# A change to a kernel

A Trainium2 kernel in raw Bass for eight cores. Each change is traced through the code before it is run; then its result is given, and at the end why.

## The inputs

From the reference program:

~~~python
kernel_name = 'mk_macaron_d1_jaxref_1024_bb3f45'
def setup_inputs(seed: int = 0):
    np.random.seed(seed)
    _w = jnp.asarray
    def _L0_attn_setup():
        import jax, jax.numpy as jnp
        import numpy as np
        B, S, E, H = (4, 4096, 1024, 16)
        D = E // H
        def _xavier(key, out_f, in_f):
            lim = float(np.sqrt(6.0 / (in_f + out_f)))
            return jax.random.uniform(key, (out_f, in_f), jnp.float32, -lim, lim)
        def _feature_map(t):
            return jax.nn.elu(t) + 1.0
        key = jax.random.key(seed)
        ks = jax.random.split(key, 9)
        x = jax.random.normal(ks[0], (B, S, E), jnp.float32)
        Wq = _xavier(ks[1], E, E)
        Wk = _xavier(ks[2], E, E)
        Wv = _xavier(ks[3], E, E)
        Wo = _xavier(ks[4], E, E)
        bq = jnp.zeros((E,), jnp.float32)
        bk = jnp.zeros((E,), jnp.float32)
        bv = jnp.zeros((E,), jnp.float32)
        bo = jnp.zeros((E,), jnp.float32)
        return {'x': x, 'Wq': Wq, 'bq': bq, 'Wk': Wk, 'bk': bk, 'Wv': Wv, 'bv': bv, 'Wo': Wo, 'bo': bo}
    _L0_attn_in = _L0_attn_setup()
    def _L0_ffn_setup():
        import jax, jax.numpy as jnp
        import numpy as np
        DIM = 1024
        MOE_HID = 512
        SHARED_HID = 2048
        N_EXPERTS = 16
        TOP_K = 2
        NORM_TOPK_PROB = True
        key = jax.random.key(seed)
        ks = jax.random.split(key, 9)
        s = 0.02
        x = jax.random.normal(ks[0], (2, 1024, DIM), dtype=jnp.float32)
        Wg = jax.random.normal(ks[1], (N_EXPERTS, DIM), dtype=jnp.float32) * s
        We_gate = jax.random.normal(ks[2], (N_EXPERTS, MOE_HID, DIM), dtype=jnp.float32) * s
        We_up = jax.random.normal(ks[3], (N_EXPERTS, MOE_HID, DIM), dtype=jnp.float32) * s
        We_down = jax.random.normal(ks[4], (N_EXPERTS, DIM, MOE_HID), dtype=jnp.float32) * s
        Ws_gate = jax.random.normal(ks[5], (SHARED_HID, DIM), dtype=jnp.float32) * s
        Ws_up = jax.random.normal(ks[6], (SHARED_HID, DIM), dtype=jnp.float32) * s
        Ws_down = jax.random.normal(ks[7], (DIM, SHARED_HID), dtype=jnp.float32) * s
        Wsg = jax.random.normal(ks[8], (1, DIM), dtype=jnp.float32) * s
        return {'x': x, 'Wg': Wg, 'We_gate': We_gate, 'We_up': We_up, 'We_down': We_down, 'Ws_gate': Ws_gate, 'Ws_up': Ws_up, 'Ws_down': Ws_down, 'Wsg': Wsg}
    _L0_ffn_in = _L0_ffn_setup()
    _d = {
        "L0_attn_x": _L0_attn_in["x"],
        "L0_attn_Wq": _L0_attn_in["Wq"],
        "L0_attn_bq": _L0_attn_in["bq"],
        "L0_attn_Wk": _L0_attn_in["Wk"],
        "L0_attn_bk": _L0_attn_in["bk"],
        "L0_attn_Wv": _L0_attn_in["Wv"],
        "L0_attn_bv": _L0_attn_in["bv"],
        "L0_attn_Wo": _L0_attn_in["Wo"],
        "L0_attn_bo": _L0_attn_in["bo"],
        "L0_ffn_Wg": _L0_ffn_in["Wg"],
        "L0_ffn_We_gate": _L0_ffn_in["We_gate"],
        "L0_ffn_We_up": _L0_ffn_in["We_up"],
        "L0_ffn_We_down": _L0_ffn_in["We_down"],
        "L0_ffn_Ws_gate": _L0_ffn_in["Ws_gate"],
        "L0_ffn_Ws_up": _L0_ffn_in["Ws_up"],
        "L0_ffn_Ws_down": _L0_ffn_in["Ws_down"],
        "L0_ffn_Wsg": _L0_ffn_in["Wsg"],
    }
    _x0 = _d["L0_attn_x"]
    _d["L0_attn_x"] = jax.random.normal(jax.random.fold_in(jax.random.key(seed), 1), (8, 2048, 1024), dtype=_x0.dtype)
    del _x0
    return _d
~~~

## The kernel

This version passes the check below. Parts that the changes do not touch are left out, as marked.

~~~python
import numpy as np
from contextlib import ExitStack
import concourse.bass as bass
import concourse.mybir as mybir
from concourse.bass_utils import run_bass_kernel_spmd
F32 = mybir.dt.float32
BF16 = mybir.dt.bfloat16
I32 = mybir.dt.int32
AF = mybir.ActivationFunctionType
ALU = mybir.AluOpType
AX = mybir.AxisListType
D = 1024
T = 2048
KC = D // 128
NCH = T // 128
# ... lines 16 to 34 left out
def build():
# ... lines 36 to 54 left out
    x1_d = nc.dram_tensor("x1_d", [T, D], F32)
    x2_d = nc.dram_tensor("x2_d", [T, D], F32)
    R1 = 16512
    R2 = R1 + 65536
    W3 = R2 + 32768
    SS = W3 + 73728
    WK = SS + 16384
    def at(name, off, shape, dtype=F32):
        return nc.alloc_sbuf_tensor_at(name, shape, dtype, offset=off)
    hsh = at("hsh", R1, [128, 16, T], BF16)
    xnTa = at("xnTa", R1, [128, KC, T], BF16)
    xn_tok = at("xn_tok", R1 + 32768, [128, NCH, D], BF16)
# ... lines 67 to 69 left out
    wgt = [at(f"wgt{l}", W3 + 24576 * l, [128, 4096], BF16) for l in range(LANES)]
    wup = [at(f"wup{l}", W3 + 24576 * l + 8192, [128, 4096], BF16) for l in range(LANES)]
    wdn = [at(f"wdn{l}", W3 + 24576 * l + 16384, [128, 4096], BF16) for l in range(LANES)]
    xin6 = [at(f"xin6_{i}", W3 + 49152 + 4096 * i, [128, D]) for i in range(6)]
    wv = at("wv", W3, [128, KC, D], BF16)
    wq = at("wq", W3 + 16384, [128, KC, D], BF16)
    bkb = at("bkb", W3 + 32768, [128, D])
    bvb = at("bvb", W3 + 36864, [128, D])
    Kacc = at("Kacc", W3 + 40960, [128, D])
    bob = at("bob", W3 + 45056, [128, D])
# ... lines 80 to 86 stand in the diff
    ss = [at(f"ss{i}", SS + 4096 * i, [128, 2048], BF16) for i in range(4)]
    wk = at("wk", SS, [128, KC, D], BF16)
    ysb = [at(f"ysb{i}", WK + 4096 * i, [128, D]) for i in range(2)]
    hT = [at(f"hT{i}", WK + 8192 + 1024 * i, [128, 512], BF16) for i in range(2)]
    ht = at("ht", WK + 10240, [128, 512], BF16)
    sg = at("sg", WK + 11264, [128, 512], BF16)
    xgT = [at(f"xgT{i}", WK + 12288 + 2048 * i, [128, KC, 128], BF16) for i in range(2)]
    xg = [at(f"xg{i}", WK + 16384 + 2048 * i, [128, D], BF16) for i in range(2)]
    ssg = at("ssg", WK + 20480, [128, 512], BF16)
    zt = at("zt", WK + 16384, [128, D], BF16)
    rL = at("rL", WK, [128, 17 * 16])
    rA = at("rA", WK + 1088, [128, 256])
    rB = at("rB", WK + 2112, [128, 256])
    oh1 = at("oh1", WK + 3136, [128, 256])
    oh2 = at("oh2", WK + 4160, [128, 256])
    rM = at("rM", WK + 5184, [128, 272], BF16)
    rk = at("rk", WK + 5728, [128, 272])
    rT = at("rT", WK + 6816, [128, 256])
    cmp = at("cmp", WK + 7840, [128, 768])
    m1 = at("m1", WK + 10912, [128, 16])
    m2 = at("m2", WK + 10976, [128, 16])
    mx = at("mx", WK + 11040, [128, 16])
    nb = at("nb", WK + 11104, [128, 16])
    be = at("be", WK + 11168, [128, 16])
    bs = at("bs", WK + 11232, [128, 16])
    eb = at("eb", WK + 11296, [128, 48])
    same = at("same", WK + 11488, [128, 48])
    posf = at("posf", WK + 11680, [128, 32])
    xn1 = [at(f"xn1_{i}", WK + 2048 * i, [128, D], BF16) for i in range(2)]
    kshi = at("kshi", WK, [128, D], BF16)
    kslo = at("kslo", WK + 2048, [128, D], BF16)
    kt = [at(f"kt{i}", WK + 4096 + 2048 * i, [128, 512]) for i in range(2)]
    kr = [at(f"kr{i}", WK + 8192 + 1024 * i, [128, 512], BF16) for i in range(2)]
    ke = [at(f"ke{i}", WK + 10240 + 1024 * i, [128, 512], BF16) for i in range(2)]
    Ksb = [at(f"Ksb{i}", WK + 12288 + 2048 * i, [128, D], BF16) for i in range(2)]
    Vsb = [at(f"Vsb{i}", WK + 16384 + 2048 * i, [128, D], BF16) for i in range(2)]
    dsb = at("dsb", WK + 16384, [16, 512])
    rbf = at("rbf", WK + 18432, [16, 512], BF16)
    ksmat = at("ksmat", WK + 19456, [128, KC, 16], BF16)
    CO = WK + 21504
# ... lines 127 to 143 left out
    mv = at("mv", CO + 2336, [128, NCH, 2])
    ve = at("ve", CO + 2464, [128, NCH])
    rs = at("rs", CO + 2528, [128, NCH])
    st = [at(f"st{i}", CO + 2592 + 64 * i, [128, 2, 6]) for i in range(2)]
    bq = at("bq", CO + 2720, [128, KC])
    nbq = at("nbq", CO + 2752, [128, KC])
    with ExitStack() as ctx:
        pb = [ctx.enter_context(nc.psum_tensor(f"pb{i}", [128, 512], F32)) for i in range(8)]
        xtb = pb[2][:, :].bitcast(BF16)
        htb = pb[3][:, :].bitcast(BF16)
        def sem(name):
            return ctx.enter_context(nc.semaphore(name))
        def sems(name, n):
            return [sem(f"{name}{i}") for i in range(n)]
        d_wg, d_sc, d_z, d_bq, d_bo = sem("d_wg"), sem("d_sc"), sem("d_z"), sem("d_bq"), sem("d_bo")
        d_ss, d_gt, d_up, d_dn = sems("d_ss", 4), sems("d_gt", 3), sems("d_up", 3), sems("d_dn", 3)
# ... lines 160 to 166 stand in the diff
        s_nx, s_xt, s_xe = sem("s_nx"), sem("s_xt"), sem("s_xe")
        s_lg, s_rt, s_rk = sem("s_lg"), sem("s_rt"), sem("s_rk")
        s_bx, s_bxe, s_g, s_u, s_sl = sem("s_bx"), sem("s_bxe"), sem("s_g"), sem("s_u"), sem("s_sl")
        s_h, s_ht, s_hte, s_d = sem("s_h"), sem("s_ht"), sem("s_hte"), sem("s_d")
        s_y0, s_y1 = sem("s_y0"), sem("s_y1")
        s_sg, s_su, s_ssl, s_hs, s_sd = sem("s_sg"), sem("s_su"), sem("s_ssl"), sem("s_hs"), sem("s_sd")
        s_ex, s_scr, s_xa, s_xb, s_x1 = sem("s_ex"), sem("s_scr"), sem("s_xa"), sem("s_xb"), sem("s_x1")
        s_k, s_kt, s_kr, s_kn, s_ke, s_kf = sem("s_k"), sem("s_kt"), sem("s_kr"), sem("s_kn"), sem("s_ke"), sem("s_kf")
        s_v, s_vv, s_kv, s_ka, s_khl = sem("s_v"), sem("s_vv"), sem("s_kv"), sem("s_ka"), sem("s_khl")
        s_ks, s_ksm, s_kvt, s_m, s_ma, s_md = sem("s_ks"), sem("s_ksm"), sem("s_kvt"), sem("s_m"), sem("s_ma"), sem("s_md")
        s_q, s_qr, s_qn, s_qe, s_qf = sem("s_q"), sem("s_qr"), sem("s_qn"), sem("s_qe"), sem("s_qf")
        s_den, s_da, s_rbf, s_r, s_qz = sem("s_den"), sem("s_da"), sem("s_rbf"), sem("s_r"), sem("s_qz")
        s_o, s_xo, s_x2 = sem("s_o"), sem("s_xo"), sem("s_x2")
        block = ctx.enter_context(nc.Block())
        def wait(e, s, v):
            if v > 0:
                e.wait_ge(s, v)
        def half(ap, n):
            return ap[:, n * 512:(n + 1) * 512]
        def ch(c):
            return slice(c * 128, (c + 1) * 128)
# ... lines 188 to 195 left out
        def _(e):
            def xt(n, c):
                i = n * 16 + c
                src = xn1[c % 2] if n == 1 else xn_tok[:, c, :]
                e.wait_ge(s_nx, i + 1)
                wait(e, s_xe, i)
                if n == 0 and c == 0:
                    e.wait_ge(s_c, 9)
                if n == 1 and c == 0:
                    e.wait_ge(s_bxe, NSLOT)
                for kc in range(KC):
                    m = e.transpose(xtb[:, ch(kc)], src[:, ch(kc)], identb[:, :])
                m.then_inc(s_xt, 1)
            def lg(f, c):
# ... lines 210 to 214 left out
                for kc in range(KC):
                    m = e.matmul(pb[3][:, c * 17:c * 17 + 17], xnT[:, kc, ch(c)], wg[:, kc, :],
                                 start=(kc == 0), stop=(kc == KC - 1))
                m.then_inc(s_lg, 1)
            def rank(f):
                e.wait_ge(s_rt, f * NRT + 16)
                if f == 1:
                    e.wait_ge(s_x2, 32)
                e.matmul(pb[4][:, 0:272], trib[:, :], rM[:, :], start=True, stop=False)
                for c in range(NCH):
                    m = e.matmul(bass.AP(pb[4], (c + 1) * 16, [[512, 128], [16, 16 - c], [1, 16]]), onesb[:, :],
                                 bass.AP(rM, c * 16, [[272, 128], [0, 16 - c], [1, 16]]),
                                 start=False, stop=(c == NCH - 1))
                m.then_inc(s_rk, 1)
            def shared(f, s):
# ... lines 230 to 232 left out
                wait(e, s_ssl, u)
                if u == 64:
                    e.wait_ge(s_da, 4)
                    e.wait_ge(s_qz, 32)
                for kc in range(KC):
                    m = e.matmul(pb[6][:, :], ss[j % 4][:, ch(kc)], xnT[:, kc, t * 512:(t + 1) * 512],
                                 start=(kc == 0), stop=(kc == KC - 1))
                m.then_inc(s_sg, 1)
                wait(e, s_hs, u)
                for kc in range(KC):
                    m = e.matmul(pb[7][:, :], ss[j % 4][:, ch(8 + kc)], xnT[:, kc, t * 512:(t + 1) * 512],
                                 start=(kc == 0), stop=(kc == KC - 1))
                m.then_inc(s_su, 1)
            def bxt(f, p):
                g = f * NSLOT + p
                e.wait_ge(d_xg[p % 2], 16 * (f * 24 + p // 2 + 1))
                wait(e, s_bxe, g)
                if p == 0:
                    e.wait_ge(s_xe, LNF[f] * 16 + 16)
                for kc in range(KC):
                    m = e.transpose(xtb[:, ch(kc)], xg[p % 2][:, ch(kc)], identb[:, :])
                m.then_inc(s_bx, 1)
            def gate_up(f, p):
# ... lines 256 to 259 left out
                wait(e, s_sl, g)
                if f and p == 0:
                    e.wait_ge(s_qn, 32)
                for kc in range(KC):
                    m = e.matmul(pb[0][:, :], xgT[p % 2][:, kc, :], half(wgt[l], kc),
# ... lines 265 to 267 left out
                wait(e, s_h, g)
                for kc in range(KC):
                    m = e.matmul(pb[1][:, :], xgT[p % 2][:, kc, :], half(wup[l], kc),
                                 start=(kc == 0), stop=(kc == KC - 1))
                m.then_inc(s_u, 1)
            def down(f, p):
# ... lines 274 to 279 left out
                wait(e, s_y0, g)
                for n in range(2):
                    if n == 1:
                        wait(e, s_y1, g)
                    for hc in range(4):
                        m = e.matmul(pb[4 + n][:, :], hT[p % 2][:, ch(hc)],
# ... lines 286 to 288 left out
            def hid_t(f, p):
                g = f * NSLOT + p
                e.wait_ge(s_h, g + 1)
                wait(e, s_hte, g)
                if p == 0:
                    e.wait_ge(s_rt, f * NRT + 1)
                for hc in range(4):
                    m = e.transpose(htb[:, ch(hc)], ht[:, ch(hc)], identb[:, :])
                m.then_inc(s_ht, 1)
            def blocks(f):
# ... lines 299 to 301 left out
                for p in range(NSLOT):
# ... lines 303 to 310 left out
                    if p == NSLOT - 1:
                        sh_down(f, 0)
# ... lines 313 to 315 left out
            def sh_down(f, c):
                b = sd_bank(f, c)
                if c == 0:
                    e.wait_ge(d_wsd, 16 * (f + 1))
                    e.wait_ge(s_hs, 64 * (f + 1))
                elif c == 1:
                    e.wait_ge(s_y0, NSLOT * (f + 1))
                    e.wait_ge(s_y1, NSLOT * (f + 1))
                else:
                    e.wait_ge(s_x1, 2 * c if f == 0 else 32 + 2 * (c - 1))
                for n in range(2):
                    for hc in range(16):
                        m = e.matmul(pb[b + n][:, :], hsh[:, hc, ch(c)],
                                     wsd[:, hc * 1024 + n * 512:hc * 1024 + n * 512 + 512],
                                     start=(hc == 0), stop=(hc == 15))
                    m.then_inc(s_sd, 1)
            def keys(c):
# ... lines 333 to 337 left out
                for n in range(2):
                    wait(e, s_kt, 2 * (c - 1) + n + 1)
                    for kc in range(KC):
                        m = e.matmul(pb[n][:, :], xnTa[:, kc, ch(c)], half(wk[:, kc, :], n),
                                     start=(kc == 0), stop=(kc == KC - 1))
                    m.then_inc(s_k, 1)
            def values(c):
# ... lines 345 to 347 left out
                for n in range(2):
                    wait(e, s_vv, 2 * (c - 1) + n + 1)
                    for kc in range(KC):
                        m = e.matmul(pb[6 + n][:, :], xnTa[:, kc, ch(c)], half(wv[:, kc, :], n),
                                     start=(kc == 0), stop=(kc == KC - 1))
                    m.then_inc(s_v, 1)
            def kv(c):
                e.wait_ge(s_kf, 2 * c + 2)
                e.wait_ge(s_vv, 2 * c + 2)
                if c == 0:
                    e.wait_ge(s_hte, NSLOT)
                for h in range(16):
                    p0, col = 64 * (h % 2), 64 * (h // 2)
                    m = e.matmul(pb[3][p0:p0 + 64, col:col + 64], Vsb[c % 2][:, h * 64:(h + 1) * 64],
                                 Ksb[c % 2][:, h * 64:(h + 1) * 64],
# ... lines 363 to 377 stand in the diff
                    e.wait_ge(d_wq, 16)
                if q < 2:
                    e.wait_ge(s_kt, 32)
                wait(e, s_qn, q - 1)
                if qc == 0:
                    e.wait_ge(s_xe, 16 + 4 * t + 4)
                for kc in range(KC):
                    m = e.matmul(pb[q % 2][:, :], wq[:, kc, ch(qc)], xnTa[:, kc, t * 512:(t + 1) * 512],
                                 start=(kc == 0), stop=(kc == KC - 1))
                m.then_inc(s_q, 1)
            def ksum():
                e.wait_ge(s_khl, 2)
                e.wait_ge(s_vv, 32)
                for kc in range(KC):
                    e.matmul(pb[6][:, kc:kc + 1], kshi[:, ch(kc)], onesb[:, 0:1], start=True, stop=False)
                    m = e.matmul(pb[6][:, kc:kc + 1], kslo[:, ch(kc)], onesb[:, 0:1], start=False, stop=True)
                m.then_inc(s_ks, 1)
            def kv_out():
                e.wait_ge(s_kvt, 2)
                e.wait_ge(d_wo, 16)
                e.wait_ge(s_x1, 32)
                for kc in range(KC):
                    for n in range(2):
                        wait(e, s_ma if n == 0 else s_md, kc)
                        e.matmul(pb[4 + n][:, :], KVTbd[:, kc, :], half(wo[:, kc, :], n),
                                 start=True, stop=True).then_inc(s_m, 1)
# ... lines 404 to 410 stand in the diff
                m.then_inc(s_den, 1)
# ... lines 412 to 422 stand in the diff
                    e.wait_ge(s_qz, 8 * t + 8)
                if c == 0:
                    e.wait_ge(s_ma, 8)
                    e.wait_ge(s_md, 8)
                else:
                    e.wait_ge(s_x2, 2 * (c - 1) + n + 1)
                for kc in range(KC):
# ... lines 430 to 436 stand in the diff
                        if (cc, n) == (2, 0):
                            xt(2, 4 * t)
                        if (cc, n) == (3, 0):
                            lg(1, 4 * t)
                            xt(2, 4 * t + 1)
# ... lines 442 to 448 stand in the diff
                    if qc >= 2:
                        recip_rows(t - 1, qc - 2)
                    if t >= 2:
                        if qc == 0:
                            xt(2, 4 * t - 6)
                        if qc == 2:
                            lg(1, 4 * t - 6)
                            xt(2, 4 * t - 5)
# ... lines 457 to 469 stand in the diff
                    if i:
                        lg(0, 4 * t + i - 1)
                lg(0, 4 * t + 3)
                for i in range(4 if t < 3 else 2):
                    shared(0, 4 * t + i)
            rank(0)
            blocks(0)
            keys_values()
            for qc in range(KC):
                query(0, qc)
            ksum()
# ... lines 481 to 491 stand in the diff
                    if (cc, n) == (0, 0):
                        xt(2, 10)
                    if (cc, n) == (0, 1):
                        lg(1, 10)
                    if (cc, n) == (1, 0):
                        xt(2, 11)
                    if (cc, n) == (1, 1):
                        lg(1, 11)
                    if (cc, n) == (2, 0):
                        xt(2, 12)
                    if (cc, n) == (3, 0):
                        lg(1, 12)
                        xt(2, 13)
            shared(1, 0)
            lg(1, 13)
            xt(2, 14)
            shared(1, 1)
            lg(1, 14)
            xt(2, 15)
# ... lines 511 to 516 left out
            for c in range(1, NCH):
                sh_down(1, c)
        @block.scalar
        def _(e):
            def evac(n, c):
# ... lines 522 to 528 left out
                e.activation(dst[:, :, ch(c)], xtb.rearrange("p (k q) -> p k q", q=128), AF.Copy).then_inc(s_xe, 1)
            def s_silu(f, s):
                u = f * 64 + s
                e.wait_ge(s_sg, u + 1)
                wait(e, s_hs, u)
                e.activation(ssg[:, :], pb[6][:, :], AF.Silu).then_inc(s_ssl, 1)
            def blocks(f):
# ... lines 536 to 538 left out
                for p in range(-1, NSLOT + 1):
                    g = f * NSLOT + p
                    if 0 <= p < NSLOT:
                        e.wait_ge(s_g, g + 1)
                        wait(e, s_h, g)
                        e.activation(sg[:, :], pb[0][:, :], AF.Silu).then_inc(s_sl, 1)
                    if p + 1 < NSLOT:
                        e.wait_ge(s_bx, g + 2)
                        wait(e, s_u, g)
                        e.activation(xgT[(p + 1) % 2][:, :, :], xtb.rearrange("p (k q) -> p k q", q=128),
                                     AF.Copy).then_inc(s_bxe, 1)
                    if p >= 1:
                        e.wait_ge(s_d, 2 * (g - 1) + 1)
                        wait(e, d_ys[(p - 1) % 2], 16 * (f * 24 + (p - 1) // 2))
                        e.activation(half(ysb[(p - 1) % 2], 0), pb[4][:, :], AF.Copy).then_inc(s_y0, 1)
# ... lines 554 to 556 left out
                wait(e, s_scr, 8 * f)
                e.activation(ex[:, 0:16], dl[:, :], AF.Exp).then_inc(s_ex, 1)
                e.activation(ex[:, 16:32], l16[:, :], AF.Exp, scale=-1.0).then_inc(s_ex, 1)
            def key_map(c):
                for n in range(2):
                    i = 2 * c + n
                    e.wait_ge(s_kt, i + 1)
                    wait(e, s_kf, i - 1)
# ... lines 565 to 569 left out
            def query_map(t, qc):
# ... lines 571 to 576 left out
                wait(e, s_qf, q - 1)
                e.activation(kr[q % 2][:, :], pb[q % 2][:, :], AF.Relu, bias=bq[:, qc:qc + 1]).then_inc(s_qr, 1)
                wait(e, s_qe, q - 1)
# ... lines 580 to 594 left out
            for c in range(NCH):
# ... lines 596 to 617 left out
            evac(2, 14)
            s_silu(1, 1)
            evac(2, 15)
            s_silu(1, 2)
            s_silu(1, 3)
            s_silu(1, 4)
            blocks(1)
        @block.vector
# ... lines 626 to 636 stand in the diff
            def norm(n, c, src):
                i = n * 16 + c
                e.wait_ge(s_rs, i + 1)
                if n == 1:
                    if c == 0:
                        e.wait_ge(d_ys[0], 16 * 24)
                        e.wait_ge(d_ys[1], 16 * 24)
                    if c >= 2:
                        e.wait_ge(s_xt, 16 + c - 1)
                    dst = xn1[c % 2][:, :]
                else:
                    dst = xn_tok[:, c, :]
                    if n == 2 and c == 0:
                        e.wait_ge(s_sd, 32)
                e.tensor_scalar(dst, src[:, :], mv[:, c, 0:1], rs[:, c:c + 1],
                                op0=ALU.subtract, op1=ALU.mult).then_inc(s_nx, 1)
# ... lines 653 to 662 left out
            def route(f):
                b = f * NRT
                e.wait_ge(s_lg, f * 16 + 16)
                if f == 1:
                    e.wait_ge(s_qe, 32)
                    e.wait_ge(s_qf, 32)
                    e.wait_ge(s_r, 32)
                    e.wait_ge(s_den, 4)
                    e.wait_ge(s_ks, 1)
                    e.wait_ge(s_kv, 16)
                    e.wait_ge(s_ex, 2)
                    e.wait_ge(s_scr, 8)
                    e.wait_ge(d_yg[0], 16 * 11)
                    e.wait_ge(d_yg[1], 16 * 11)
                    e.wait_ge(d_yg[2], 16 * 10)
                    for l in range(LANES):
                        e.wait_ge(d_gt[l], 16 * STEPS)
                        e.wait_ge(d_up[l], 16 * STEPS)
                        e.wait_ge(d_dn[l], 16 * STEPS)
                else:
                    e.wait_ge(s_c, 9)
                L3 = bass.AP(rL, 0, [[272, 128], [17, 16], [1, 16]])
                e.tensor_copy(rL[:, :], pb[3][:, 0:272]).then_inc(s_rt, 1)
# ... lines 686 to 691 left out
                e.tensor_tensor(v3(rB, 16, 16), v3(rA, 16, 16), over_c(iotaD, 16, 16),
                                op=ALU.mult).then_inc(s_rt, 1)
# ... lines 694 to 699 left out
                e.scalar_tensor_tensor(v3(rA, 16, 16), v3(oh1, 16, 16), -BIG, L3,
                                       op0=ALU.mult, op1=ALU.add).then_inc(s_rt, 1)
# ... lines 702 to 708 left out
                e.tensor_tensor(v3(rT, 16, 16), v3(rB, 16, 16), over_c(iotaD, 16, 16),
                                op=ALU.mult).then_inc(s_rt, 1)
# ... lines 711 to 717 left out
                e.tensor_tensor(rM[:, 0:256], oh1[:, :], oh2[:, :], op=ALU.add).then_inc(s_rt, 1)
# ... lines 719 to 726 left out
                e.tensor_reduce(nb[:, :], v3(cmp, 16, 16), axis=AX.X, op=ALU.add).then_inc(s_rt, 1)
                e.wait_ge(s_rt, b + 19)
                e.tensor_tensor_scan(be[:, :], nb[:, :], nb[:, :], 0.0, op0=ALU.add,
# ... lines 730 to 733 left out
                e.scalar_tensor_tensor(v3(rT, 16, 16), over_c(bs, 16, 16), 128.0,
                                       bass.AP(rk, 0, [[272, 128], [16, 16], [1, 16]]),
                                       op0=ALU.mult, op1=ALU.add).then_inc(s_rt, 1)
                e.wait_ge(s_rt, b + 22)
                e.tensor_tensor(rA[:, :], oh1[:, :], rT[:, :], op=ALU.mult).then_inc(s_rt, 1)
                e.tensor_tensor(rB[:, :], oh2[:, :], rT[:, :], op=ALU.mult).then_inc(s_rt, 1)
                e.wait_ge(s_rt, b + 23)
                e.tensor_reduce(posf[:, 0:16], v3(rA, 16, 16), axis=AX.X, op=ALU.add).then_inc(s_rt, 1)
                e.wait_ge(s_rt, b + 24)
                e.tensor_reduce(posf[:, 16:32], v3(rB, 16, 16), axis=AX.X, op=ALU.add).then_inc(s_rt, 1)
# ... lines 744 to 748 left out
                e.tensor_reduce(eb[:, :], v3(cmp, 48, 16), axis=AX.X, op=ALU.add).then_inc(s_rt, 1)
# ... lines 750 to 755 left out
                e.tensor_scalar(eb[:, :], eb[:, :], 128.0, iotaP[:, 0:1], op0=ALU.mult,
                                op1=ALU.add).then_inc(s_rt, 1)
                e.wait_ge(s_rt, b + 33)
                e.scalar_tensor_tensor(eb[:, :], same[:, :], SKIP, eb[:, :], op0=ALU.mult,
                                       op1=ALU.add).then_inc(s_rt, 1)
                e.wait_ge(s_rt, b + 34)
                e.tensor_copy(idx[:, :], eb[:, :]).then_inc(s_rt, 1)
            def blocks(f):
# ... lines 764 to 766 left out
                for p in range(NSLOT + 1):
                    g = f * NSLOT + p
                    if p < NSLOT:
                        e.wait_ge(s_sl, g + 1)
                        e.wait_ge(s_u, g + 1)
                        wait(e, s_ht, g)
                        e.tensor_mul(ht[:, :], sg[:, :], pb[1][:, :]).then_inc(s_h, 1)
                    if p >= 1:
                        e.wait_ge(s_d, 2 * (g - 1) + 2)
                        wait(e, d_ys[(p - 1) % 2], 16 * (f * 24 + (p - 1) // 2))
                        e.tensor_copy(half(ysb[(p - 1) % 2], 1), pb[5][:, :]).then_inc(s_y1, 1)
                    if p < NSLOT:
                        e.wait_ge(s_ht, g + 1)
                        wait(e, s_d, 2 * (g - 1))
# ... lines 781 to 783 left out
            def scores(f):
# ... lines 785 to 788 left out
                e.tensor_scalar(ex1[:, :], ex[:, :], 1.0, None, op0=ALU.add).then_inc(s_scr, 1)
# ... lines 790 to 792 left out
                e.tensor_scalar(sc[:, :], ex1[:, :], 0.5, None, op0=ALU.mult).then_inc(s_scr, 1)
                e.wait_ge(s_scr, b + 3)
                e.tensor_tensor(s2c[:, :], sc[:, 0:16], ex[:, 0:16], op=ALU.mult).then_inc(s_scr, 5)
                e.wait_ge(s_scr, b + 8)
            def combine_routed(f, c):
# ... lines 798 to 800 left out
                e.scalar_tensor_tensor(xin[c % 3][:, :], yg[y % 3][:, :], sc[:, c:c + 1], xin[c % 3][:, :],
                                       op0=ALU.mult, op1=ALU.add).then_inc(s_xa, 1)
                e.wait_ge(s_xa, f * 16 + c + 1)
                e.wait_ge(d_yg[(y + 1) % 3], 16 * ((y + 1) // 3 + 1))
                e.scalar_tensor_tensor(xin[c % 3][:, :], yg[(y + 1) % 3][:, :], s2c[:, c:c + 1], xin[c % 3][:, :],
                                       op0=ALU.mult, op1=ALU.add).then_inc(s_xb, 1)
            def combine_shared(f, c):
                bank = 6 if (c == 0 or (f == 1 and c % 2 == 0)) else 4
                e.wait_ge(s_xb, f * 16 + c + 1)
                for n in range(2):
                    e.wait_ge(s_sd, f * 32 + 2 * c + n + 1)
                    e.scalar_tensor_tensor(half(xin[c % 3], n), pb[bank + n][:, :], sc[:, 16 + c:17 + c],
                                           half(xin[c % 3], n), op0=ALU.mult, op1=ALU.add).then_inc(s_x1, 1)
                if f == 0:
                    e.wait_ge(s_x1, 2 * c + 2)
                    stats(1, c, xin[c % 3])
            def key_bias(c, n):
                i = 2 * c + n
                e.wait_ge(s_k, i + 1)
                wait(e, s_ke, i - 1)
                if i == 0:
                    e.wait_ge(d_bo, 48)
                e.tensor_tensor(kt[n][:, :], pb[n][:, :], half(bkb, n), op=ALU.add).then_inc(s_kt, 1)
            def value_bias(c, n):
                i = 2 * c + n
                e.wait_ge(s_v, i + 1)
                wait(e, s_kv, c - 1)
                e.tensor_tensor(half(Vsb[c % 2], n), pb[6 + n][:, :], half(bvb, n), op=ALU.add).then_inc(s_vv, 1)
            def key_sum(c, n):
                i = 2 * c + n
                e.wait_ge(s_ke, i + 1)
                wait(e, s_kv, c - 1)
                wait(e, s_ka, c - 1)
                e.tensor_tensor(half(Ksb[c % 2], n), kr[n][:, :], ke[n][:, :], op=ALU.add).then_inc(s_kf, 1)
            def keys_values():
                combine_routed(0, 0)
                combine_shared(0, 0)
                norm(1, 0, xin[0])
                combine_routed(0, 1)
                for c in range(NCH):
                    if c + 1 < NCH:
                        combine_shared(0, c + 1)
                    key_bias(c, 0)
# ... lines 844 to 853 stand in the diff
                q = t * 8 + qc
                e.wait_ge(s_qe, q + 1)
                if t >= 2 and qc == 0:
                    e.wait_ge(s_o, 8 * (t - 1))
                if q == 0:
                    e.wait_ge(s_v, 32)
                e.tensor_tensor(Qf[t % 2][:, qc, :], kr[q % 2][:, :], ke[q % 2][:, :],
                                op=ALU.add).then_inc(s_qf, 1)
            def recip(t):
                e.wait_ge(s_den, t + 1)
                wait(e, s_rbf, t)
                if t == 0:
                    e.wait_ge(s_kv, 16)
                e.tensor_scalar(dsb[:, :], pb[6][0:16, :], Z_EPS, None, op0=ALU.add).then_inc(s_da, 1)
                e.wait_ge(s_da, t + 1)
                wait(e, s_r, 8 * t)
                with nc.allow_low_precision(reason="a cast of the float32 reciprocal, which the broadcast takes as bf16"):
                    e.reciprocal(rbf[:, :], dsb[:, :]).then_inc(s_rbf, 1)
            def q_scale(t, k):
                e.wait_ge(s_r, 8 * t + k + 1)
# ... lines 874 to 900 stand in the diff
                    if qc >= 2:
# ... lines 902 to 908 stand in the diff
                for i in range(4):
                    c = 4 * t + i
                    e.wait_ge(d_xin[c % 6], 16 * (c // 6 + 1))
                    stats(0, c, xin6[c % 6])
                    if c:
                        norm(0, c - 1, xin6[(c - 1) % 6])
                    if t:
                        s_mul(0, c - 4)
            norm(0, 15, xin6[15 % 6])
# ... lines 918 to 922 left out
            e.wait_ge(s_kv, 16)
# ... lines 924 to 928 left out
            e.wait_ge(s_ks, 1)
            e.wait_ge(s_z0, 3)
            for i in range(2):
                e.tensor_copy(bass.AP(ksmat, 64 * i * 128 + i, [[128, 64], [18, KC]]),
                              pb[6][64 * i:64 * i + 64, 0:KC]).then_inc(s_ksm, 1)
            for kc in range(KC):
                e.wait_ge(s_m, 2 * kc + 2)
                e.tensor_copy(Mw[:, kc, 512:1024], pb[5][:, :]).then_inc(s_md, 1)
            recip(0)
# ... lines 938 to 953 stand in the diff
            blocks(1)
            scores(1)
            for c in range(NCH):
                combine_routed(1, c)
                combine_shared(1, c)
        @block.gpsimd
        def _(e):
            last_row = e.to_reg(NEXP * 128 - 1)
            def rstd(n, c):
                i = n * 16 + c
                e.wait_ge(s_mv, i + 1)
                if n and c == 0:
                    e.wait_ge(s_nx, n * 16)
                e.tensor_scalar(ve[:, c:c + 1], mv[:, c, 1:2], LN_EPS, None, op0=ALU.add).then_inc(s_ve, 1)
                e.wait_ge(s_ve, i + 1)
# ... lines 969 to 1009 left out
            def dispatch(f):
                e.wait_ge(s_nx, LNF[f] * 16 + 16)
# ... lines 1012 to 1022 left out
                load_gate(f, 0)
                for c in range(8, 16):
                    scatter(0, c)
                load_up(f, 0)
                for c in range(8):
                    scatter(1, c)
                load_down(f, 0)
                for c in range(8, 16):
# ... lines 1031 to 1038 stand in the diff
                if f == 1:
                    e.wait_ge(s_m, 16)
                    e.wait_ge(s_r, 32)
                load_gate(f, 2)
                load_up(f, 2)
                ss_after(f, -1)
                load_down(f, 2)
            def blocks(f):
# ... lines 1047 to 1062 left out
            def gather(f, q):
# ... lines 1064 to 1071 left out
                elif f == 1:
                    e.wait_ge(s_r, 32)
# ... lines 1074 to 1098 left out
            for c in range(NCH):
# ... lines 1100 to 1106 left out
            def kacc(c):
# ... lines 1108 to 1110 left out
                else:
                    e.wait_ge(s_ka, c)
                    e.tensor_tensor(Kacc[:, :], Kacc[:, :], Ksb[c % 2][:, :], op=ALU.add).then_inc(s_ka, 1)
            rstd(1, 0)
            for c in range(NCH):
# ... lines 1116 to 1118 left out
                if c + 1 < NCH:
# ... lines 1120 to 1125 left out
            for i in range(3):
                e.wait_ge(d_xst[i], 16 * ((18 - i) // 3))
            e.memset(KVTbd[:, :, :], 0.0).then_inc(s_z0, 1)
            e.memset(esel[:, :], 0.0).then_inc(s_z0, 1)
            e.wait_ge(s_z0, 2)
            e.affine_select(out=bass.AP(esel, 0, [[KC * 128, 16], [128, KC], [64, 2], [1, 64]]),
                            in_=bass.AP(esel, 0, [[KC * 128, 16], [128, KC], [64, 2], [1, 64]]),
                            compare_op=ALU.not_equal, fill=1.0, base=0,
                            pattern=[[-2, KC], [-1, 2], [0, 64]], channel_multiplier=1).then_inc(s_es, 1)
            kacc(NCH - 1)
            e.wait_ge(s_ka, 16)
            e.wait_ge(s_xt, 32)
            e.tensor_copy(kshi[:, :], Kacc[:, :]).then_inc(s_khl, 1)
            e.wait_ge(s_khl, 1)
            e.tensor_tensor(kslo[:, :], Kacc[:, :], kshi[:, :], op=ALU.subtract).then_inc(s_khl, 1)
            e.wait_ge(s_kv, 16)
            e.memset(ksmat[:, :, :], 0.0).then_inc(s_z0, 1)
# ... lines 1143 to 1156 stand in the diff
        @block.sync
        def _(e):
            def blocks(f):
                e.wait_ge(d_sc, 512 * (f + 1))
                e.wait_ge(s_rt, NRT * (f + 1))
                for p in range(2):
                    e.dma_start(xg[p][:, :], xs_d[blk(p) * 128:(blk(p) + 1) * 128, :]).then_inc(d_xg[p], 16)
                for p in range(NSLOT + 2):
# ... lines 1165 to 1179 left out
            for c in range(1, NCH):
                if c >= 6:
                    e.wait_ge(s_nx, c - 5)
# ... lines 1183 to 1189 left out
            e.dma_start(bob[:, :], bass.AP(bo_d, 0, [[0, 128], [1, D]])).then_inc(d_bo, 16)
            for c in range(NCH):
                e.wait_ge(s_x1, 2 * c + 2)
                e.dma_start(x1_d[c * 128:(c + 1) * 128, :], xin[c % 3][:, :]).then_inc(d_xst[c % 3], 16)
                if c + 3 < NCH:
                    e.wait_ge(d_xst[c % 3], 16 * (c // 3 + 1))
                    e.wait_ge(s_nx, 16 + c + 1)
                    e.dma_start(xin[c % 3][:, :], x_in[(c + 3) * 128:(c + 4) * 128, :]).then_inc(d_xr[0][c % 3], 16)
            for i in range(3):
                e.wait_ge(d_xst[i], 16 * ((18 - i) // 3))
# ... lines 1200 to 1218 stand in the diff
                e.wait_ge(s_x1, 32 + 2 * c + 2)
                e.dma_start(out[c * 128:(c + 1) * 128, :], xin[c % 3][:, :]).then_inc(d_out[c % 3], 16)
                if c + 3 < NCH:
                    e.wait_ge(d_out[c % 3], 16 * (c // 3 + 1))
                    e.dma_start(xin[c % 3][:, :], x2_d[(c + 3) * 128:(c + 4) * 128, :]).then_inc(d_xr[1][c % 3], 16)
            for i in range(3):
                e.wait_ge(d_out[i], 16 * ((18 - i) // 3))
    return nc
# ... lines 1227 to 1270 left out
~~~

## The check

Each version is built for the chip and then run in the instruction-level simulator with its race detector on. The run must end, and the outputs must be finite and agree with the reference within bounds. A version can fail by a data race, a semaphore race, a deadlock, NaN or inf, wrong values, a read of memory that it has not written, or a refusal by the build. The simulator fills memory that was never written with NaN and refuses most reads of bytes that still belong to an earlier tile.

## Change 1, to the kernel above

~~~diff
--- before.py
+++ after.py
@@ -80,7 +80,8 @@
     xin = [at(f"xin{i}", W3 + 49152 + 4096 * i, [128, D]) for i in range(3)]
     yg = [at(f"yg{i}", W3 + 61440 + 4096 * i, [128, D]) for i in range(3)]
     Qf = [at(f"Qf{i}", W3 + 8192 * i, [128, KC, 512], BF16) for i in range(2)]
-    x1r = [at(f"x1r{i}", W3 + 32768 + 4096 * i, [128, D]) for i in range(3)]
+    x1r = [at(f"x1r{i}", off, [128, D]) for i, off in
+           enumerate((W3 + 32768, W3 + 36864, W3 + 40960, W3 + 69632, WK + 12288, WK))]
     Mw = at("Mw", W3 + 49152, [128, KC, D], BF16)
     KVTbd = at("KVTbd", W3 + 65536, [128, KC, 128], BF16)
     esel = at("esel", W3 + 67584, [16, KC * 128], BF16)
@@ -160,7 +161,7 @@
         d_wsd, d_wk, d_wv, d_wq, d_wo = sem("d_wsd"), sem("d_wk"), sem("d_wv"), sem("d_wq"), sem("d_wo")
         d_yg, d_xin = sems("d_yg", 3), sems("d_xin", 6)
         d_xr = [sems("d_xra", 3), sems("d_xrb", 3)]
-        d_xst, d_x1r, d_x2s, d_out = sems("d_xst", 3), sems("d_x1r", 3), sems("d_x2s", 3), sems("d_out", 3)
+        d_xst, d_x1r, d_x2s, d_out = sems("d_xst", 3), sems("d_x1r", 6), sems("d_x2s", 6), sems("d_out", 3)
         d_xg, d_ys = sems("d_xg", 2), sems("d_ys", 2)
         s_c, s_nbq, s_zt, s_es, s_z0 = sem("s_c"), sem("s_nbq"), sem("s_zt"), sem("s_es"), sem("s_z0")
         s_bn, s_mv, s_ve, s_rs = sem("s_bn"), sem("s_mv"), sem("s_ve"), sem("s_rs")
@@ -363,15 +364,16 @@
                                  start=(c == 0 and h < 2), stop=(c == NCH - 1 and h >= 14))
                 m.then_inc(s_kv, 1)
             def keys_values():
+                sh_down(0, 1)
+                xt(1, 0)
                 for c in range(NCH):
-                    xt(1, c)
-                    if c + 1 < NCH:
-                        sh_down(0, c + 1)
                     keys(c)
                     values(c)
-                    if c:
-                        kv(c - 1)
-                kv(NCH - 1)
+                    if c + 1 < NCH:
+                        xt(1, c + 1)
+                    if c + 2 < NCH:
+                        sh_down(0, c + 2)
+                    kv(c)
             def query(t, qc):
                 q = t * 8 + qc
                 if q == 0:
@@ -404,7 +406,7 @@
             def denom(t):
                 e.wait_ge(s_qf, 8 * t + 8)
                 e.wait_ge(s_ksm, 2)
-                wait(e, s_da, t)
+                wait(e, s_qz, 8 * t)
                 for kc in range(KC):
                     m = e.matmul(pb[6][0:16, :], ksmat[:, kc, :], Qf[t % 2][:, kc, :],
                                  start=(kc == 0), stop=(kc == KC - 1))
@@ -412,11 +414,13 @@
             def recip_rows(t, k):
                 r = 8 * t + k
                 e.wait_ge(s_rbf, t + 1)
-                wait(e, s_qz, r)
+                wait(e, s_qz, r - 1)
                 if r == 0:
                     e.wait_ge(s_es, 1)
                     e.wait_ge(s_vv, 32)
-                e.matmul(pb[7][:, :], esel[:, ch(k)], rbf[:, :], start=True, stop=True).then_inc(s_r, 1)
+                if k == 1:
+                    e.wait_ge(s_da, t + 1)
+                e.matmul(pb[7 - k % 2][:, :], esel[:, ch(k)], rbf[:, :], start=True, stop=True).then_inc(s_r, 1)
             def out_proj(t, cc, n):
                 c = 4 * t + cc
                 if cc == 0 and n == 0:
@@ -430,7 +434,7 @@
                     m = e.matmul(pb[4 + n][:, :], Qf[t % 2][:, kc, ch(cc)], half(Mw[:, kc, :], n),
                                  start=(kc == 0), stop=(kc == KC - 1))
                 m.then_inc(s_o, 1)
-            def out_quarter(t, after):
+            def out_quarter(t):
                 for cc in range(4):
                     for n in range(2):
                         out_proj(t, cc, n)
@@ -442,7 +446,11 @@
                         if t == 2 and 2 * cc + n >= 2:
                             recip_rows(3, 2 * cc + n - 2)
                 lg(1, 4 * t + 1)
-                after()
+                if t < 2:
+                    denom(t + 1)
+                else:
+                    recip_rows(3, 6)
+                    recip_rows(3, 7)
             def query_quarter(t):
                 for qc in range(KC):
                     query(t, qc)
@@ -457,13 +465,9 @@
                         if qc == 4:
                             lg(1, 4 * t - 5)
                 recip_rows(t - 1, 6)
-                denom(t)
                 recip_rows(t - 1, 7)
-            def nothing():
-                pass
-            def last_rows():
-                recip_rows(3, 6)
-                recip_rows(3, 7)
+                if t == 3:
+                    denom(3)
             for t in range(4):
                 for i in range(4):
                     xt(0, 4 * t + i)
@@ -481,11 +485,11 @@
             kv_out()
             denom(0)
             query_quarter(1)
-            out_quarter(0, nothing)
+            out_quarter(0)
             query_quarter(2)
-            out_quarter(1, nothing)
+            out_quarter(1)
             query_quarter(3)
-            out_quarter(2, last_rows)
+            out_quarter(2)
             for cc in range(4):
                 for n in range(2):
                     out_proj(3, cc, n)
@@ -626,11 +630,12 @@
         def _(e):
             def stats(n, c, src):
                 i = n * 16 + c
-                if c == 0 and n:
-                    e.wait_ge(s_nx, n * 16)
-                    e.wait_ge(s_ve, n * 16)
+                if c == 0 and n == 1:
+                    e.wait_ge(s_nx, 16)
+                    e.wait_ge(s_ve, 16)
                 wait(e, s_mv, i - 1)
-                e.bn_stats(st[c % 2][:, 0, :], half(src, 0)).then_inc(s_bn, 1)
+                if n < 2:
+                    e.bn_stats(st[c % 2][:, 0, :], half(src, 0)).then_inc(s_bn, 1)
                 e.bn_stats(st[c % 2][:, 1, :], half(src, 1)).then_inc(s_bn, 1)
                 e.wait_ge(s_bn, 2 * i + 2)
                 e.bn_aggr(mv[:, c, :], st[c % 2][:, :, :]).then_inc(s_mv, 1)
@@ -844,10 +849,10 @@
                     if c + 1 < NCH:
                         norm(1, c + 1, xin[(c + 1) % 3])
                     key_bias(c, 1)
+                    value_bias(c, 0)
+                    value_bias(c, 1)
                     if c + 2 < NCH:
                         combine_routed(0, c + 2)
-                    value_bias(c, 0)
-                    value_bias(c, 1)
                     key_sum(c, 0)
                     key_sum(c, 1)
             def query_sum(t, qc):
@@ -874,27 +879,34 @@
                 e.wait_ge(s_qf, 8 * t + k + 1)
                 if k == 0:
                     e.wait_ge(s_den, t + 1)
-                e.tensor_tensor(Qf[t % 2][:, k, :], Qf[t % 2][:, k, :], pb[7][:, :], op=ALU.mult).then_inc(s_qz, 1)
+                e.tensor_tensor(Qf[t % 2][:, k, :], Qf[t % 2][:, k, :], pb[7 - k % 2][:, :],
+                                op=ALU.mult).then_inc(s_qz, 1)
             def resid(c, n):
                 e.wait_ge(s_o, 2 * c + n + 1)
                 e.wait_ge(s_xo, c + 1)
-                e.tensor_tensor(half(x1r[c % 3], n), pb[4 + n][:, :], half(x1r[c % 3], n),
+                e.tensor_tensor(half(x1r[c % 6], n), pb[4 + n][:, :], half(x1r[c % 6], n),
                                 op=ALU.add).then_inc(s_x2, 1)
-                if n == 1:
-                    e.wait_ge(s_x2, 2 * c + 2)
-                    stats(2, c, x1r[c % 3])
+                e.wait_ge(s_x2, 2 * c + n + 1)
+                if n == 0:
+                    if c == 0:
+                        e.wait_ge(s_nx, 32)
+                        e.wait_ge(s_ve, 32)
+                    e.wait_ge(s_mv, 32 + c - 1)
+                    e.bn_stats(st[c % 2][:, 0, :], half(x1r[c % 6], 0)).then_inc(s_bn, 1)
+                else:
+                    stats(2, c, x1r[c % 6])
             def out_quarter(t):
                 for cc in range(4):
                     c = 4 * t + cc
                     resid(c, 0)
                     if cc:
-                        norm(2, c - 1, x1r[(c - 1) % 3])
+                        norm(2, c - 1, x1r[(c - 1) % 6])
                     if t == 2 and cc >= 1:
                         q_scale(3, 2 * cc - 2)
                     resid(c, 1)
                     if t == 2 and cc >= 1:
                         q_scale(3, 2 * cc - 1)
-                norm(2, 4 * t + 3, x1r[(4 * t + 3) % 3])
+                norm(2, 4 * t + 3, x1r[(4 * t + 3) % 6])
             def query_quarter(t):
                 for qc in range(KC):
                     query_sum(t, qc)
@@ -902,7 +914,8 @@
                         q_scale(t - 1, qc - 2)
                 q_scale(t - 1, 6)
                 q_scale(t - 1, 7)
-                recip(t)
+                if t == 3:
+                    recip(3)
             e.wait_ge(d_bq, 16)
             e.tensor_scalar(nbq[:, :], bq[:, :], -1.0, None, op0=ALU.mult).then_inc(s_nbq, 1)
             for t in range(4):
@@ -938,16 +951,18 @@
             for t in range(1, 4):
                 query_quarter(t)
                 out_quarter(t - 1)
+                if t < 3:
+                    recip(t)
                 if t == 3:
                     q_scale(3, 6)
                     q_scale(3, 7)
             for cc in range(4):
                 resid(12 + cc, 0)
                 if cc:
-                    norm(2, 11 + cc, x1r[(11 + cc) % 3])
+                    norm(2, 11 + cc, x1r[(11 + cc) % 6])
                 resid(12 + cc, 1)
             s_mul(1, 0)
-            norm(2, 15, x1r[15 % 3])
+            norm(2, 15, x1r[15 % 6])
             s_mul(1, 1)
             s_mul(1, 2)
             route(1)
@@ -1031,8 +1046,8 @@
                     scatter(1, c)
                 load_gate(f, 1)
                 if f == 1:
-                    for i in range(3):
-                        e.wait_ge(d_x2s[i], 16 * ((18 - i) // 3))
+                    for i in range(6):
+                        e.wait_ge(d_x2s[i], 16 * ((21 - i) // 6))
                     e.wait_ge(s_nx, 48)
                 load_up(f, 1)
                 load_down(f, 1)
@@ -1143,14 +1158,14 @@
             for j in range(4):
                 load_ss(1, j)
             def resid_bias(c):
-                e.wait_ge(d_x1r[c % 3], 16 * (c // 3 + 1))
-                e.tensor_tensor(x1r[c % 3][:, :], x1r[c % 3][:, :], bob[:, :], op=ALU.add).then_inc(s_xo, 1)
-            for c in range(3):
+                e.wait_ge(d_x1r[c % 6], 16 * (c // 6 + 1))
+                e.tensor_tensor(x1r[c % 6][:, :], x1r[c % 6][:, :], bob[:, :], op=ALU.add).then_inc(s_xo, 1)
+            for c in range(4):
                 resid_bias(c)
             for c in range(NCH):
                 rstd(2, c)
-                if c + 3 < NCH:
-                    resid_bias(c + 3)
+                if c + 4 < NCH:
+                    resid_bias(c + 4)
             blocks(1)
             for q in range(32):
                 gather(1, q)
@@ -1200,19 +1215,24 @@
             e.wait_ge(s_kt, 32)
             e.wait_ge(s_vv, 32)
             e.wait_ge(s_khl, 2)
-            for c in range(3):
+            for c in range(6):
+                if c == 4:
+                    e.wait_ge(s_kv, 16)
+                if c == 5:
+                    e.wait_ge(s_ks, 1)
                 e.dma_start(x1r[c][:, :], x1_d[c * 128:(c + 1) * 128, :]).then_inc(d_x1r[c], 16)
             for c in range(NCH):
                 e.wait_ge(s_x2, 2 * c + 2)
-                e.dma_start(x2_d[c * 128:(c + 1) * 128, :], x1r[c % 3][:, :]).then_inc(d_x2s[c % 3], 16)
-                if c + 3 < NCH:
-                    e.wait_ge(d_x2s[c % 3], 16 * (c // 3 + 1))
-                    e.wait_ge(s_nx, 32 + c + 1)
-                    e.dma_start(x1r[c % 3][:, :], x1_d[(c + 3) * 128:(c + 4) * 128, :]).then_inc(d_x1r[c % 3], 16)
+                e.dma_start(x2_d[c * 128:(c + 1) * 128, :], x1r[c % 6][:, :]).then_inc(d_x2s[c % 6], 16)
+                if c >= 1 and c + 5 < NCH:
+                    b = c - 1
+                    e.wait_ge(d_x2s[b % 6], 16 * (b // 6 + 1))
+                    e.wait_ge(s_nx, 32 + b + 1)
+                    e.dma_start(x1r[b % 6][:, :], x1_d[(b + 6) * 128:(b + 7) * 128, :]).then_inc(d_x1r[b % 6], 16)
             blocks(1)
             e.wait_ge(s_d, 4 * NSLOT)
-            for i in range(3):
-                e.wait_ge(d_x2s[i], 16 * ((18 - i) // 3))
+            for i in range(6):
+                e.wait_ge(d_x2s[i], 16 * ((21 - i) // 6))
             for c in range(3):
                 e.dma_start(xin[c][:, :], x2_d[c * 128:(c + 1) * 128, :]).then_inc(d_xr[1][c], 16)
             for c in range(NCH):
~~~

### Trace

1. Hunks in order.
- `x1r`: six buffers at W3+32768, +36864, +40960, +69632, WK+12288 and WK.
- `d_x1r`, `d_x2s`: six semaphores each.
- PE `keys_values`: `xt`, `sh_down` and `kv` reordered.
- `denom`: waits `s_qz` instead of `s_da`. `recip_rows`: alternates banks 7 and 6.
- PE `out_quarter`/`query_quarter`: `denom(1)` and `denom(2)` move to the end of `out_quarter(0)` and `(1)`; `denom(3)` stays in the query quarter.
- Vector: `stats` split by halves, `value_bias` earlier, `q_scale` on two banks, `recip` moved.
- GpSimd: `resid_bias` leads by four; `d_x2s` waits cover six.
- Sync: six initial loads, with each reload one chunk late.

2. PE reorder: can the first trips lock? PE runs `sh_down(0,1)`, `xt(1,0)`, `keys(0)`, `values(0)`, `xt(1,1)`, `sh_down(0,2)`, `kv(0)`. `xt(1,1)` waits `s_nx` 18, from `norm(1,1)` on Vector after `key_bias(0,0)`, which needs from PE only `keys(0)`. `sh_down(0,2)` waits `s_x1` 4, from `combine_shared(0,1)`, whose matmuls are already queued. `values(1)` needs `s_vv` 1 and 2, and `value_bias(0,*)` waits for no `kv`. At c=14, `xt(1,15)` runs and `sh_down` stops at 15; at c=15 only keys, values and kv remain. Scalar's order is left out, but evac then key map per chunk is all that these semaphores imply. No cycle appears in the printed waits.

3. Banks 6 and 7 in `recip_rows`. Row r waits `s_qz` r-1, so the scale of row r-2, the last reader of the same bank, is done. For k=1, `wait_ge(s_da, t + 1)` keeps PE off bank 6 until `recip` has read the denominators. `denom(t)` waits `s_qz` 8t, so both banks' readers from the previous quarter have ended. The Trainium skill's PSUM page makes same-bank PE write against Vector read an error; here each pair is ordered. For t=0, `s_vv` 32 clears bank 7, and `denom` waits `s_ksm` 2 for bank 6.

4. Does moving `denom` change the data? `denom(1)` closes `out_quarter(0)`, and needs `s_qf` 16 and `s_qz` 8, both from query quarter 1. Vector runs `recip(1)` after its `out_quarter(0)`, then `q_scale(1,0)` in quarter 2 after `s_den` 2. So `Qf[1]` is read unscaled. `denom(2)` follows the same path. `denom(3)` follows `recip_rows(2,7)` and waits `s_qz` 24; Vector does `q_scale(2,7)`, then `recip(3)`. Every recip occurs once: 0, 1, 2, 3. Closed.

5. Split statistics. For chunk c, `resid(c,0)` waits `s_x2` 2c+1, then issues `bn_stats` half 0. `resid(c,1)` waits 2c+2 and calls `stats(2,...)`, which skips half 0 and waits `s_bn` 2(32+c)+2. Two increments per chunk are retained. `st[c%2]` reuse waits `s_mv` 32+c-1, covering chunk c-2; at c=0 that is 31, covering global chunk 30, the last use of `st[0]`. Closed.

6. Buffer pipeline. Sync at c=1 reloads b=0 with chunk 6 after `d_x2s[0]` 16 and `s_nx` 33. `norm(2,0)` follows `resid(1,0)`, so it precedes `s_x2` 4. GpSimd does `resid_bias(6)` after `rstd(2,2)`, while `resid(6,0)` needs `s_xo` 7: satisfied. Last reload: c=10, b=9 loads chunk 15. The final counts (21-i)//6 are 3,3,3,3,2,2, matching 16 chunks. No deadlock follows.

7. First writes to new places. W3+69632..73728 is the old `yg[2]`; esel ends at 67584+2048 = 69632, so there is no overlap. The last combine precedes `s_x1` 32, and sync has waited the `d_xst` stores that follow it. WK+12288 holds `Ksb`; PE readers end at `s_kv` 16 and GpSimd readers before `s_khl` 2. WK holds `kshi` and `kslo`; `s_ks` 1 covers their reads. The loads are ordered.

8. Last reads of the new places: who overwrites WK after chunk 11? `x1r[5]` is WK..WK+4096 and serves chunks 5 and 11. `rL` is WK..WK+1088, `rA` starts at WK+1088, `rB` at WK+2112, `oh1` at WK+3136. `route(1)` first writes `e.tensor_copy(rL[:, :], pb[3][:, 0:272])`. Its waits before that are all printed: `s_lg`, `s_qe`, `s_qf`, `s_r`, `s_den`, `s_ks`, `s_kv`, `s_ex`, `s_scr`, `d_yg`, `d_gt`, `d_up`, `d_dn`. None is `d_x2s`. Vector's own `norm(2,11)` orders its reads of the buffer, but not the DMA's read.

9. Is the store of chunk 11 finished by another chain? It is `dma_start(x2_d[...], x1r[5])`, signalling `d_x2s[5]` to 32. Sync waits `d_x2s[b % 6]` only for b=0..9, because of `c + 5 < NCH`; the highest value asked of `d_x2s[5]` there is 16, for chunk 5. The full wait stands in sync after `blocks(1)`, and in GpSimd after `load_gate(f, 1)` in `dispatch(1)`. GpSimd's wait leads to weight loads, whereas `route(1)` starts on `s_lg` 32, which follows from norms, transposes and evacuations. The omitted route-independent lines are unchanged from code whose `d_x2s` had three entries, so an index 5 there cannot occur. Chunks 12–15 issue later stores on the queue, but nobody on Vector's path waits for them either. The Trainium skill's DMA page gives the completion semaphore as the ordering available to the author. So the DMA read of WK and Vector's write of `rL` are unordered.

10. Next `x1r[4]`, WK+12288..16384: chunk 10's store is its last reader, with `d_x2s[4]` 32. Scalar's `xgT` at WK+12288 is written in `blocks(1)` after `bxt(1,0)`. Sync issues the `xg` loads on `d_sc` and `s_rt`; the printed GpSimd `d_x2s` wait follows the scatters. Lines of `dispatch` are left out, so this second pair is less certain. The four W3 buffers are safe: `load_up(1,1)`, `load_down(1,1)` and the later lane-2 loads stand behind the six waits and `s_nx` 48. `load_gate(1,1)` covers W3+24576..32768 and touches none.

11. Weighing: the bank alternation, moved denominators, counts and reorder all close. The new WK placement does not, because the guard for the stores sits in GpSimd's weight loading while Vector's routing scratch reuses the bytes earlier. In time the store probably ends before routing, so values may come out right and a detector using elapsed overlap could be silent; a detector that demands an ordering reports `route(1)` against chunk 11's store. The forecast is a data race there first.

Verdict before the run: it fails with a data race (chance of passing: 14 in 100).

### Result

The version failed with a data race.

~~~text
RaceCondition: Single-core race (core 0)
WRITE(rL_104) without proper synchronization with prior op READ(x1r5_83) that updates d_x2s5 to 32, but this WRITE only waited on d_x2s5 >= 16. The prior op is SDMA packets on HWDGE queue of SP (qSPDynamicHW) engines 0,1,2,3,4,5,6,7,8,9,10,11,12,13,14,15 (#175 on engine 0).
Prior Instruction I-17277 :  SP DMACopy out=[dt.float32@x2_d_set+1441792:[[1024, 128], [1, 1024]]] in=[dt.float32@x1r5_83_set:[[1024, 128], [1, 1024]]] queue=qSPDynamicHW mode=Copy oob_is_err=True cce_op=AluOpType.bypass single_packet=False ant_dge_precooked=True  update:S[d_x2s5]+=16
Current Instruction I-14670 : DVE TensorCopy out=[dt.float32@rL_104_set:[[272, 128], [1, 272]]] in=[dt.float32@pb3_set:[[512, 128], [1, 272]]]  update:S[s_rt]++1
~~~

## Trying a fix

Step 9 found it: the message's read of `x1r5_83` raising `d_x2s5` to 32 is chunk 11's store, and the unguarded write is `route(1)` into `rL`. Step 10's `x1r[4]` pair is waited for at the same place, and `s_rt` orders the later `xgT` writes.

~~~diff
--- before.py
+++ after.py
@@ -681,4 +681,6 @@
                     e.wait_ge(d_yg[1], 16 * 11)
                     e.wait_ge(d_yg[2], 16 * 10)
+                    e.wait_ge(d_x2s[4], 32)
+                    e.wait_ge(d_x2s[5], 32)
                     for l in range(LANES):
                         e.wait_ge(d_gt[l], 16 * STEPS)
~~~

Slots 4 and 5 each serve two chunks, 4 and 10, 5 and 11, so 32 is the full count of both. The stores need only `s_x2`, raised on Vector before `route(1)`, and reload conditions that do not depend on routing, so no cycle appears. Every later writer of the WK scratch follows `s_rt` or Vector order. The remaining risk is a second race hidden by this one; the printed waits show none. Chance of passing: 87 in 100.

The patched version passed the check.

The patched version passed, so the named race is gone; it was not run on a chip. The wait in `route(1)` supplies the missing order and keeps the change whole, giving up routing's overlap with both stores. The `d_x2s[4]` line, untested alone, could stand in Scalar's `blocks(1)` before the first `xgT` write. "Every later writer of the WK scratch" is false: `s_silu(1, 1)` writes `ssg` at `WK + 20480` without `s_rt`, outside both moved buffers.

## Why change 1 failed

The Trainium skill's DMA page gives the completion semaphore at its full count as the ordering an author has; here it would have ordered Vector's write of `rL` after the read by chunk 11's store, but Vector had only `d_x2s5` >= 16 of the 32. Before the change the three `x1r` buffers lay at W3+32768 to W3+45056, away from the routing scratch.

On a chip the hazard is real: an early write would put logits into `x2_d`. Whether timing ever allows it is not run.

The trace in hindsight. The forecast was right, by the right cause: steps 8 and 9 decided it.

Step 2 rested on Scalar's left-out order; the patched version settles that it does not deadlock in the simulator. Step 10's second pair is not in the message; the patched version waits for it too, and whether it raced alone is not run.

To carry over. When a DMA-read buffer is moved onto bytes that a later phase reuses as scratch, check that the first writer there, on its own engine, is ordered after the full completion count of the buffer's last store; waits for reloads stop one round short of it.
